# A change to a kernel

A Trainium2 kernel in raw Bass. Each change is traced through the code before it is run; then its result is given, and at the end why.

## The reference

~~~python
import numpy as np
import jax
import jax.numpy as jnp
def _softmax(x, axis=-1):
    return jax.nn.softmax(x, axis=axis)
def _gelu(x):
    return jax.nn.gelu(x, approximate=True)
def _silu(x):
    return jax.nn.silu(x)
def _sigmoid(x):
    return jax.nn.sigmoid(x)
def _layernorm(x, axis=-1, eps=1e-05):
    m = jnp.mean(x, axis=axis, keepdims=True)
    v = jnp.var(x, axis=axis, keepdims=True)
    return (x - m) / jnp.sqrt(v + eps)
def _scatter_add(tgt, idx, src, axis=0):
    return tgt.at[idx].add(src)
def _segment_sum(src, seg, n):
    return jax.ops.segment_sum(src, seg, n)
kernel_name = 'mk_rec_standalone_d1_rec_r8_6679c5'
def setup_inputs(seed: int=0):
    np.random.seed(seed)
    _w = jnp.asarray
    def _rec_inputs():
        import jax
        import jax.numpy as jnp
        _rk = jax.random.key(seed)
        r_x = 0.00021031 + 1.00007 * jax.random.normal(jax.random.fold_in(_rk, 1), (2048, 64, 128), jnp.float32)
        return r_x
    r_x = _rec_inputs()
    def _L0_rec_setup():
        import jax, jax.numpy as jnp
        import numpy as np
        NUM_FEATURES = 64
        _IU, _JU = np.triu_indices(NUM_FEATURES, k=1)
        key = jax.random.key(seed)
        x = jax.random.normal(key, (512, NUM_FEATURES, 128), dtype=jnp.float32)
        return {'x': x}
    _L0_rec_all = _L0_rec_setup()
    _L0_rec_in = {k: v for k, v in _L0_rec_all.items() if k in ()}
    del _L0_rec_all
    return {'r_x': r_x}
def reference(r_x):
    import jax
    import jax.numpy as jnp
    def _L0_rec_ref(x):
        import jax, jax.numpy as jnp
        import numpy as np
        NUM_FEATURES = 64
        _IU, _JU = np.triu_indices(NUM_FEATURES, k=1)
        gram = jnp.einsum('bfd,bgd->bfg', x, x)
        return gram[:, _IU, _JU]
    y = _L0_rec_ref(r_x)
    return y
_drawn_inputs = setup_inputs
def setup_inputs(seed=0):
    import zlib
    import numpy as np
    out = dict(_drawn_inputs(seed))
    spreads = {}
    factors = {}
    for name, (base, spread) in spreads.items():
        noise = np.random.default_rng([zlib.crc32(name.encode()), seed]).standard_normal(out[name].shape)
        drawn = base * np.exp(spread * noise) if base else spread * noise
        out[name] = jnp.asarray(drawn.astype(out[name].dtype))
    for name, factor in factors.items():
        out[name] = (out[name] * factor).astype(out[name].dtype)
    return out
~~~

## The kernel

This version passes the check below.

~~~python
def build(nc, x, out):
    import concourse.bass as bass
    import concourse.mybir as mybir
    from contextlib import ExitStack
    fp32 = mybir.dt.float32
    ALU = mybir.AluOpType
    P = 128
    BLK = 32
    B, F, D = x.shape
    NOUT = out.shape[1]
    HF = F // 2
    FPP = 8
    UB = P * FPP // F
    HP = P // 2
    UNITS = B // UB
    PAIRS = UB // 2
    GU = BLK // PAIRS
    GROUPS = UNITS // GU
    SG = 2
    SU = SG * GU
    STORES = GROUPS // SG
    XS, TS, XTS, GS, QS = 8, 4, 4, 4, 2
    BODY = QS * SU
    TURNS = UNITS // BODY
    BG = BODY // GU
    PBODY = 2 * GU
    STEP = TS // 2
    PTURNS = UNITS // PBODY
    assert BODY % XS == BODY % XTS == PBODY % XS == PBODY % XTS == PBODY % GS == 2 * PBODY % TS == 0
    assert PBODY % STEP == 0
    assert UNITS == TURNS * BODY == PTURNS * PBODY
    N0 = sum(F - 1 - i for i in range(HF))
    N1 = NOUT - N0
    SQ = HF * F + HF
    def rows_of(half, first, end):
        return [(half, i, min(2, end - i)) for i in range(first, end, 2)]
    UPPER = rows_of(0, 0, HF - 2) + [(0, HF - 2, 1), (0, HF - 1, 1)]
    LOWER = rows_of(1, 0, HF - 2) + [(1, HF - 2, 1)]
    FIRST = rows_of(0, 0, 9)
    REST = rows_of(0, 9, HF)
    MIXED = [piece for pair in zip(REST, LOWER) for piece in pair] + LOWER[len(REST):]
    NF, NP = len(FIRST), len(MIXED)
    FIRST_AT = {5: (0, 1), 7: (2, 3), 9: (4,)}
    x_units = x.rearrange("(u b) (g t) d -> u (b g) (t d)", b=UB, t=FPP)
    out_stores = out.rearrange("(s g b h) n -> s h b g n", g=SG, b=BLK, h=2)
    with ExitStack() as ctx:
        def sb(name, shape):
            return ctx.enter_context(nc.sbuf_tensor(name, shape, fp32))
        def sem(name):
            return ctx.enter_context(nc.semaphore(name))
        x_sb = sb("x_sb", [P, XS, FPP * D])
        xt_sb = sb("xt_sb", [P, XTS, UB * F])
        gram_sb = sb("gram_sb", [P, 2, F, BLK])
        square = sb("square", [P, QS, SG, SQ])
        upper = sb("upper", [P, QS, SG, N0])
        lower = sb("lower", [P, QS, SG, N1])
        ident = sb("ident", [P, P])
        xt_ps = ctx.enter_context(nc.psum_tensor("xt_ps", [P, TS, FPP, HP], fp32))
        gram_ps = ctx.enter_context(nc.psum_tensor("gram_ps", [P, GS, F, PAIRS], fp32))
        ident_zeroed = sem("ident_zeroed")
        ident_ready = sem("ident_ready")
        padded = sem("padded")
        loaded = [sem(f"loaded{s}") for s in range(XS)]
        begun = sem("begun")
        transposed = sem("transposed")
        moved = sem("moved")
        grams = sem("grams")
        evicted = sem("evicted")
        swapped = sem("swapped")
        packed = sem("packed")
        packed_first = sem("packed_first")
        packed_up = sem("packed_up")
        packed_low = [sem(f"packed_low{a}") for a in range(SG)]
        stored = [sem(f"stored{s}") for s in range(QS)]
        stored_last = sem("stored_last")
        block = ctx.enter_context(nc.Block())
        def known(turn):
            return isinstance(turn, int)
        def turns(eng, body):
            body(0)
            with eng.Fori(1, TURNS) as turn:
                body(turn)
        def store_half(eng, done, turn, s, g0, g1, half):
            p0, rows, cols = ((0, upper, slice(0, N0)), (HF, lower, slice(N0, NOUT)))[half]
            for h in range(2):
                q0 = h * F + p0
                eng.dma_start(out_stores[turn * QS + s, h, :, g0:g1, cols],
                              rows[q0:q0 + BLK, s, g0:g1, :]).then_inc(done, 16)
        def pack(eng, copy, done, before, s, g0, g1, pieces, only=None):
            for n, (half, i, count) in enumerate(pieces):
                if only is not None and n not in only:
                    continue
                rows, j0 = ((upper, 0), (lower, HF))[half]
                same = [m for m in range(n) if pieces[m][0] == half]
                if same:
                    eng.wait_ge(done, before + same[-1] + 1)
                width = F - 1 - j0 - i
                at = sum(F - 1 - j0 - r for r in range(i))
                start = (s * SG + g0) * SQ + (j0 + i + 1) * HF + i
                src = bass.AP(square[:, :, :, :].tensor, start,
                              [[QS * SG * SQ, P], [SQ, g1 - g0], [HF + 1, count], [HF, width]])
                dst = rows[:, s, g0:g1, at:at + count * width].rearrange("p a (r j) -> p a r j", r=count)
                copy(dst, src).then_inc(done, 1)
        @block.gpsimd
        def _(pool):
            nc.gpsimd.memset(ident[:, :], 0.0).then_inc(ident_zeroed, 1)
            pool.wait_ge(ident_zeroed, 1)
            nc.gpsimd.affine_select(out=ident[:, :], in_=ident[:, :], compare_op=ALU.not_equal, fill=1.0,
                                    base=0, pattern=[[-1, P]], channel_multiplier=1).then_inc(ident_ready, 1)
            pool.wait_ge(padded, 1)
            for n in range(STORES - 1):
                turn, s = n // QS, n % QS
                pool.wait_ge(swapped, (n + 1) * SG)
                if turn > 0:
                    pool.wait_ge(stored[s], turn * 64)
                pack(pool, nc.gpsimd.tensor_copy, packed, n * NP, s, 0, SG, MIXED)
                pool.wait_ge(packed, (n + 1) * NP)
                pool.wait_ge(packed_first, (n + 1) * NF)
                for half in range(2):
                    store_half(pool, stored[s], turn, s, 0, SG, half)
            pool.wait_ge(swapped, GROUPS - 1)
            pool.wait_ge(stored[QS - 1], (TURNS - 1) * 64)
            pack(pool, nc.gpsimd.tensor_copy, packed, (STORES - 1) * NP, QS - 1, 0, SG - 1, REST)
        @block.sync
        def _(sp):
            def body(turn):
                for k in range(BODY):
                    if not (known(turn) and k < XS):
                        sp.wait_ge(transposed, 2 * (turn * BODY + k - XS + 1))
                    sp.dma_start(x_sb[:, k % XS, :], x_units[turn * BODY + k]).then_inc(loaded[k % XS], 16)
            turns(sp, body)
            t, s = TURNS - 1, QS - 1
            sp.wait_ge(packed_low[0], len(LOWER))
            store_half(sp, stored_last, t, s, 0, 1, 1)
            sp.wait_ge(packed, (STORES - 1) * NP + len(REST))
            sp.wait_ge(packed_first, STORES * NF)
            store_half(sp, stored_last, t, s, 0, 1, 0)
            sp.wait_ge(packed_low[1], len(LOWER))
            store_half(sp, stored_last, t, s, 1, 2, 1)
            sp.wait_ge(packed_up, len(UPPER))
            store_half(sp, stored_last, t, s, 1, 2, 0)
            for s in range(QS):
                sp.wait_ge(stored[s], 64 * (TURNS - (s == QS - 1)))
            sp.wait_ge(stored_last, 64 * SG)
        @block.tensor
        def _(pe):
            def transpose_unit(turn, k):
                pe.wait_ge(loaded[k % XS], 16 * (turn * (PBODY // XS) + k // XS + 1))
                if not (known(turn) and turn * 2 * PBODY + 2 * k < TS):
                    pe.wait_ge(moved, turn * 2 * PBODY + 2 * k + 2 - TS)
                pe.sem_inc(begun, 1)
                for t in range(FPP):
                    for half in range(2):
                        p0 = half * HP
                        last = nc.tensor.transpose(xt_ps[:, (2 * k + half) % TS, t, :],
                                                   x_sb[p0:p0 + HP, k % XS, t * D:(t + 1) * D],
                                                   ident[p0:p0 + HP, p0:p0 + HP])
                        if t == FPP - 1:
                            last.then_inc(transposed, 1)
            def gram_unit(turn, k):
                pe.wait_ge(moved, 2 * (turn * PBODY + k + 1))
                if not (known(turn) and turn * PBODY + k < GS):
                    pe.wait_ge(evicted, turn * PBODY + k - GS + 1)
                for m in range(PAIRS):
                    for h in range(2):
                        xb = xt_sb[:, k % XTS, (2 * m + h) * F:(2 * m + h + 1) * F]
                        last = nc.tensor.matmul(gram_ps[h * F:(h + 1) * F, k % GS, :, m], xb, xb,
                                                start=True, stop=True)
                last.then_inc(grams, 1)
            def body(turn):
                for k0 in range(0, PBODY, STEP):
                    for k in range(k0, k0 + STEP):
                        transpose_unit(turn, k)
                    if not (known(turn) and turn * PBODY + k0 < STEP):
                        for k in range(k0 - STEP, k0):
                            gram_unit(turn, k)
            pe.wait_ge(ident_ready, 1)
            body(0)
            with pe.Fori(1, PTURNS) as turn:
                body(turn)
            for k in range(PBODY - STEP, PBODY):
                gram_unit(PTURNS - 1, k)
        @block.scalar
        def _(act):
            def move_half(turn, k, half):
                act.wait_ge(transposed, 2 * (turn * BODY + k) + half + 1)
                if half == 0 and not (known(turn) and turn * BODY + k < XTS):
                    act.wait_ge(grams, turn * BODY + k - XTS + 1)
                dst = xt_sb[:, k % XTS, half * HP * FPP:(half + 1) * HP * FPP].rearrange("d (c t) -> d c t", t=FPP)
                nc.scalar.copy(dst, xt_ps[:, (2 * k + half) % TS, :, :].rearrange("d t c -> d c t")).then_inc(moved, 1)
            def pack_first(turn, n, g1, only=None):
                if known(turn) and turn * QS + n < 0:
                    return
                act.wait_ge(padded, 1)
                act.wait_ge(swapped, (turn * QS + n) * SG + g1)
                if not (known(turn) and turn + n // QS == 0):
                    act.wait_ge(stored[n % QS], 64 * (turn + n // QS))
                pack(act, nc.scalar.copy, packed_first, (turn * QS + n) * NF, n % QS, 0, g1, FIRST, only)
            def body(turn):
                for k in range(BODY):
                    for half in range(2):
                        move_half(turn, k, half)
                    for behind, only in FIRST_AT.items():
                        if k % SU == behind % SU:
                            pack_first(turn, k // SU - 1 - behind // SU, SG, only)
            body(0)
            body(1)
            with act.Fori(2, TURNS) as turn:
                body(turn)
            t, s = TURNS - 1, QS - 1
            pack_first(t, s - 1, SG, FIRST_AT[9])
            act.wait_ge(swapped, GROUPS - 1)
            act.wait_ge(stored[s], t * 64)
            pack(act, nc.scalar.copy, packed_low[0], 0, s, 0, 1, LOWER)
            pack_first(t, s, 1)
            act.wait_ge(swapped, GROUPS)
            pack(act, nc.scalar.copy, packed_low[1], 0, s, 1, 2, LOWER)
        @block.vector
        def _(dve):
            nc.vector.memset(square[:, :, :, HF * F:SQ], 0.0).then_inc(padded, 1)
            def evict_unit(turn, k):
                dve.wait_ge(grams, turn * BODY + k + 1)
                g = k // GU
                if k % GU == 0 and not (known(turn) and turn * BG + g < 2):
                    dve.wait_ge(swapped, turn * BG + g - 1)
                m = k % GU * PAIRS
                nc.vector.tensor_copy(gram_sb[:, g % 2, :, m:m + PAIRS], gram_ps[:, k % GS, :, :]).then_inc(evicted, 1)
            def swap_group(turn, g):
                for u in range(GU):
                    evict_unit(turn, g * GU + u)
                dve.wait_ge(evicted, (turn * BG + g + 1) * GU)
                s, a = g // SG, g % SG
                if a == 0 and not (known(turn) and turn == 0):
                    dve.wait_ge(packed, (turn * QS + s - QS + 1) * NP)
                    dve.wait_ge(packed_first, (turn * QS + s - QS + 1) * NF)
                nc.vector.transpose(square[:, s, a, 0:HF * F].rearrange("p (j i) -> p j i", j=F),
                                    gram_sb[:, g % 2, :, :]).then_inc(swapped, 1)
            def body(turn):
                for g in range(BG):
                    swap_group(turn, g)
            body(0)
            with dve.Fori(1, TURNS) as turn:
                body(turn)
            dve.wait_ge(padded, 1)
            dve.wait_ge(swapped, GROUPS)
            dve.wait_ge(stored[QS - 1], (TURNS - 1) * 64)
            pack(dve, nc.vector.tensor_copy, packed_up, 0, QS - 1, SG - 1, SG, UPPER)
_IN = "r_x"
def kernel(**inputs):
    import numpy as np
    import concourse.bacc as bacc
    from concourse import mybir
    from concourse.bass_utils import run_bass_kernel_spmd
    a = np.ascontiguousarray(inputs[_IN])
    batches, features, _ = a.shape
    nc = bacc.Bacc("TRN2", target_bir_lowering=False, num_devices=1)
    x = nc.dram_tensor("x", a.shape, mybir.dt.float32, kind="ExternalInput").ap()
    out = nc.dram_tensor("out", (batches, features * (features - 1) // 2), mybir.dt.float32,
                         kind="ExternalOutput").ap()
    build(nc, x, out)
    r = run_bass_kernel_spmd(nc, [{"x": a}], core_ids=[0])
    return r.results[0]["out"]
~~~

## The check

Each version is built for the chip and then run in the instruction-level simulator with its race detector on. The run must end, and the outputs must be finite and agree with the reference within bounds. A version can fail by a data race, a semaphore race, a deadlock, NaN or inf, wrong values, a read of memory that it has not written, or a refusal by the build. The simulator fills memory that was never written with NaN and refuses most reads of bytes that still belong to an earlier tile. The race detector takes semaphore waits and drains, with what follows from them, as order. Queue order serves between TensorE's matmuls and transposes, except in the row-tile case below; on another engine it does not order a compute instruction's write after an earlier compute instruction's read, whatever the distance. It also counts as data races, when nothing orders them, two engines on one PSUM bank and 32-partition quadrant, reads included; two matmuls from different row tiles of one tiling mode into one bank and quadrant; and two Pool instructions in which different Q7 cores both read or both write the same 16 partitions, the cores being counted from each operand's start partition. A wait on an engine's compute instruction covers its earlier compute instructions. Most reads of SBUF or PSUM bytes last written under another tensor's name are refused, padding included.

## Change 1, to the kernel above

~~~diff
--- before.py
+++ after.py
@@ -11,7 +11,8 @@
     HF = F // 2
     FPP = 8
     UB = P * FPP // F
-    HP = P // 2
+    Q = 4
+    HP = P // Q
     UNITS = B // UB
     PAIRS = UB // 2
     GU = BLK // PAIRS
@@ -19,14 +20,14 @@
     SG = 2
     SU = SG * GU
     STORES = GROUPS // SG
-    XS, TS, XTS, GS, QS = 8, 4, 4, 4, 2
+    XS, TS, XTS, GS, QS = 8, 2, 4, 4, 2
     BODY = QS * SU
     TURNS = UNITS // BODY
     BG = BODY // GU
     PBODY = 2 * GU
-    STEP = TS // 2
+    STEP = TS
     PTURNS = UNITS // PBODY
-    assert BODY % XS == BODY % XTS == PBODY % XS == PBODY % XTS == PBODY % GS == 2 * PBODY % TS == 0
+    assert BODY % XS == BODY % XTS == PBODY % XS == PBODY % XTS == PBODY % GS == PBODY % TS == 0
     assert PBODY % STEP == 0
     assert UNITS == TURNS * BODY == PTURNS * PBODY
     N0 = sum(F - 1 - i for i in range(HF))
@@ -55,7 +56,7 @@
         upper = sb("upper", [P, QS, SG, N0])
         lower = sb("lower", [P, QS, SG, N1])
         ident = sb("ident", [P, P])
-        xt_ps = ctx.enter_context(nc.psum_tensor("xt_ps", [P, TS, FPP, HP], fp32))
+        xt_ps = ctx.enter_context(nc.psum_tensor("xt_ps", [P, Q, TS, FPP, HP], fp32))
         gram_ps = ctx.enter_context(nc.psum_tensor("gram_ps", [P, GS, F, PAIRS], fp32))
         ident_zeroed = sem("ident_zeroed")
         ident_ready = sem("ident_ready")
@@ -126,7 +127,7 @@
             def body(turn):
                 for k in range(BODY):
                     if not (known(turn) and k < XS):
-                        sp.wait_ge(transposed, 2 * (turn * BODY + k - XS + 1))
+                        sp.wait_ge(transposed, Q * (turn * BODY + k - XS + 1))
                     sp.dma_start(x_sb[:, k % XS, :], x_units[turn * BODY + k]).then_inc(loaded[k % XS], 16)
             turns(sp, body)
             t, s = TURNS - 1, QS - 1
@@ -144,21 +145,23 @@
             sp.wait_ge(stored_last, 64 * SG)
         @block.tensor
         def _(pe):
-            def transpose_unit(turn, k):
-                pe.wait_ge(loaded[k % XS], 16 * (turn * (PBODY // XS) + k // XS + 1))
-                if not (known(turn) and turn * 2 * PBODY + 2 * k < TS):
-                    pe.wait_ge(moved, turn * 2 * PBODY + 2 * k + 2 - TS)
+            def transpose_step(turn, k0):
+                for k in range(k0, k0 + STEP):
+                    pe.wait_ge(loaded[k % XS], 16 * (turn * (PBODY // XS) + k // XS + 1))
+                if not (known(turn) and turn * PBODY + k0 == 0):
+                    pe.wait_ge(moved, turn * PBODY + k0)
                 pe.sem_inc(begun, 1)
-                for t in range(FPP):
-                    for half in range(2):
-                        p0 = half * HP
-                        last = nc.tensor.transpose(xt_ps[:, (2 * k + half) % TS, t, :],
-                                                   x_sb[p0:p0 + HP, k % XS, t * D:(t + 1) * D],
-                                                   ident[p0:p0 + HP, p0:p0 + HP])
-                        if t == FPP - 1:
-                            last.then_inc(transposed, 1)
+                for k in range(k0, k0 + STEP):
+                    for t in range(FPP):
+                        for q in range(Q):
+                            p0 = q * HP
+                            last = nc.tensor.transpose(xt_ps[:, q, k % TS, t, :],
+                                                       x_sb[p0:p0 + HP, k % XS, t * D:(t + 1) * D],
+                                                       ident[p0:p0 + HP, p0:p0 + HP])
+                            if t == FPP - 1:
+                                last.then_inc(transposed, 1)
             def gram_unit(turn, k):
-                pe.wait_ge(moved, 2 * (turn * PBODY + k + 1))
+                pe.wait_ge(moved, turn * PBODY + k + 1)
                 if not (known(turn) and turn * PBODY + k < GS):
                     pe.wait_ge(evicted, turn * PBODY + k - GS + 1)
                 for m in range(PAIRS):
@@ -169,8 +172,7 @@
                 last.then_inc(grams, 1)
             def body(turn):
                 for k0 in range(0, PBODY, STEP):
-                    for k in range(k0, k0 + STEP):
-                        transpose_unit(turn, k)
+                    transpose_step(turn, k0)
                     if not (known(turn) and turn * PBODY + k0 < STEP):
                         for k in range(k0 - STEP, k0):
                             gram_unit(turn, k)
@@ -182,12 +184,12 @@
                 gram_unit(PTURNS - 1, k)
         @block.scalar
         def _(act):
-            def move_half(turn, k, half):
-                act.wait_ge(transposed, 2 * (turn * BODY + k) + half + 1)
-                if half == 0 and not (known(turn) and turn * BODY + k < XTS):
+            def move_unit(turn, k):
+                act.wait_ge(transposed, Q * (turn * BODY + (k // STEP + 1) * STEP))
+                if not (known(turn) and turn * BODY + k < XTS):
                     act.wait_ge(grams, turn * BODY + k - XTS + 1)
-                dst = xt_sb[:, k % XTS, half * HP * FPP:(half + 1) * HP * FPP].rearrange("d (c t) -> d c t", t=FPP)
-                nc.scalar.copy(dst, xt_ps[:, (2 * k + half) % TS, :, :].rearrange("d t c -> d c t")).then_inc(moved, 1)
+                dst = xt_sb[:, k % XTS, :].rearrange("d (q c t) -> d q c t", q=Q, t=FPP)
+                nc.scalar.copy(dst, xt_ps[:, :, k % TS, :, :].rearrange("d q t c -> d q c t")).then_inc(moved, 1)
             def pack_first(turn, n, g1, only=None):
                 if known(turn) and turn * QS + n < 0:
                     return
@@ -198,8 +200,7 @@
                 pack(act, nc.scalar.copy, packed_first, (turn * QS + n) * NF, n % QS, 0, g1, FIRST, only)
             def body(turn):
                 for k in range(BODY):
-                    for half in range(2):
-                        move_half(turn, k, half)
+                    move_unit(turn, k)
                     for behind, only in FIRST_AT.items():
                         if k % SU == behind % SU:
                             pack_first(turn, k // SU - 1 - behind // SU, SG, only)
~~~

### Trace

1. The hunks in order.
- Constants: `Q = 4`, `HP = P // Q` = 32.
- Constants: `TS` 4 -> 2 and `STEP = TS` = 2 (still 2). The assert loses its factor of 2.
- PSUM: `xt_ps` becomes `[P, Q, TS, FPP, HP]`.
- SP: the `transposed` wait counts 4 per unit.
- PE: `transpose_unit` becomes `transpose_step`, with two `loaded` waits, one `moved` wait and one `begun` increment, then 64 transposes over four 32-row tiles. `gram_unit` counts `moved` by unit.
- PE body: it calls the step function.
- ACT: `move_half` becomes `move_unit`, one copy over all four q, waiting for a whole step. The ACT body calls it once per unit.

2. Constants. UB = 16, UNITS = 128, PAIRS = 8, GU = 4, GROUPS = 32, SU = 8, BODY = 16, TURNS = 8, PBODY = 8, PTURNS = 16. The asserts hold: 16%8, 16%4, 8%8, 8%4, 8%4 and 8%2 are all 0, and 128 = 8*16 = 16*8. `HP` is used only in `xt_ps` and the transposes, so nothing else shifts.

3. PSUM size and banks. `xt_ps` takes 4*2*8*32*4 = 8192 bytes per partition, four banks. The old one was 4*8*64*4 = 8192. `gram_ps` is 4*64*8*4 = 8192. The total is 16384, exactly the eight banks. In `xt_ps` the q step is 2*8*32*4 = 2048 bytes, so q is the bank, and slots k%2 = 0 and 1 are the two 1 KiB halves of that bank. A transpose output is 32 fp32 = 128 bytes inside one bank.

4. Do different row tiles write one bank? Tile q reads `x_sb[32q:32q+32]` with `ident[32q:32q+32, 32q:32q+32]` and writes `xt_ps[:, q, ...]`, bank q only. The Trainium skill, on PSUM, says that TensorE writes from different row tiles into one bank and quadrant collide. Here each bank has one row tile for the whole run. The grams contract over all 128 rows and write the other four banks. No conflict.

5. Are the operands legal? Starts are 0, 32, 64 and 96, with 32 rows each. The skill's TensorE page names row positions 0/32/64/96 and measures four row tiles of K=32. In is [32,128], out [128,32], identity [32,32] with the diagonal inside it, since `affine_select` fills the full 128 diagonal. Everything is fp32. Whether the builder has its own objection to start 96 cannot be read here; the stated hardware rule allows it.

6. Do the flags clear something live? Each transpose may clear the bits of bank q. The skill says that only bits are cleared, not data, and nothing accumulates in that bank. Slot 0's data survives transposes into slot 1.

7. Both slots share a bank. Can ACT read slot 0 while PE writes slot 1? `act.wait_ge(transposed, Q * (turn * BODY + (k // STEP + 1) * STEP))`: for k=0 and k=1 it is 8, and for k=2 it is 16. PE issues four increments per unit, at t=7 for each q, so 8 is reached only after unit 1's last transpose. The copy of unit 0 therefore starts after both units are written. Middle trip: turn=3, k=6 gives 4*(48+8)=224, the end of unit 55. Last: turn 7, k=15 gives 4*128 = 512, the total. Closed in this direction.

8. Can PE start the next step while ACT reads? `pe.wait_ge(moved, turn * PBODY + k0)`: the step of units 2,3 waits for 2, and units 8,9 (turn 1, k0=0) for 8. Those are all copies before the step, in ACT order with one increment each. Step 0 writes untouched banks. The wait stands before `pe.sem_inc(begun, 1)`, which precedes every transpose of the step, so tiles 1 to 3 are behind it as well as tile 0. Closed.

9. Could an increment from one row tile meet a wait meant for another? SP waits for 4*(u-7) after single units, so unit u-7's fourth increment matters. If tile 0 of the next unit could complete ahead of tile 3 of this one, the wait would be unsafe. The skill's TensorE page states that MATMULs start and complete in program order, including across tiles, and the check says that a wait on an instruction covers its earlier ones. The four increments come in order q=0..3, so the value 4n is unit n-1's q=3. All of them come from one engine. Closed.

10. `loaded` waits: 16*(turn+1) for slots k and k+1, all 0..7 within PBODY=8. SP reloads slot k%8 after unit u-8 is transposed. For u=8 the wait is 4*(8-8+1) = 4, unit 0 complete. For u=127 it is 480, unit 119. PE's two waits cover both units that the step reads. Since SP runs ahead by up to eight units and a step needs two, no cycle arises.

11. Layout of the move. The source dims are d,q,c,t with steps 512,1,32; the destination `(q c t)` puts element (32q+c)*8+t. With p = b*8+g = 32q+c, that is b*64+g*8+t = b*64+f. `gram_unit` reads `(2m+h)*F` onwards, which matches. The size is 4*32*8 = 1024 = UB*F. Partition plus three free dims is the form that `pack` already gives ACT. A read spanning several banks is allowed by the skill's page on advanced details; ScalarE may read fp32 PSUM.

12. `xt_sb` hazards. `gram_unit` waits for `moved` >= unit+1: unit 0 waits 1; turn 1, k=-2 waits 7 (unit 6, slot 2, and -2%4=2); the tail k=7 at turn 15 waits 128. ACT waits `grams` >= unit-3 before reusing slot unit%4, e.g. unit 4 waits 1. Every copy now has that wait, where only half 0 had it before. Gram results do not cross banks.

13. Is there a cycle? PE order is T(0,1), T(2,3), G(0,1), T(4,5), G(2,3). T(k0) needs `moved` k0; ACT unit k0-1 needs T(k0-2), already issued, and `grams` k0-4, issued earlier. ACT unit k0+1 needs `grams` k0-2, that is G(k0-4,k0-3), which stands before T(k0). The new whole-step wait asks only for transposes whose own `moved` wait excludes that step. No loop.

14. ACT's packing adds waits. At k=13 it waits `swapped` 2, needing units 0..7 evicted; G(6,7) follows T(8,9), which needs `moved` 8, while 14 units are already moved. DVE, swapping group 2n, waits for `packed_first` of store n-2, finished after ACT unit 8n+1. That unit needs T(8n,8n+1) and `grams` 8n-2; the grams' `evicted` waits reach only to units DVE has evicted before that swap. The tail packs follow the last move. Nothing blocks.

15. Weighing. No fault found. The riskiest new access is ACT's read of four banks whose other halves PE also writes; it closes by the whole-step `transposed` wait on one side and `pe.wait_ge(moved, turn * PBODY + k0)` on the other. What remains is a build objection to row position 96, or stricter treatment of cross-tile completion. The forecast is a pass.

Verdict before the run: it passes the check (chance of passing: 87 in 100).

### Result

The version passed the check. It also gave the right result on a Trainium2 chip.

## Why change 1 passed

A near version failed with a data race:

~~~text
PsumBankConflict: PSUM bank conflict (core 0): PE WRITE(xt_ps) and the earlier Activation READ(xt_ps) both use PSUM bank 0, partitions 0-31, and nothing orders them: the earlier instruction is Activation instruction #1 and engine PE is only synchronized with Activation instructions through #0.
Prior Instruction I-2117 : ACT TensorCopy wait:S[transposed]>=4 out=[dt.float32@xt_sb_set:[[4096, 128], [1, 1024]]] in=[dt.float32@xt_ps_set:[[2048, 128], [512, 4], [1, 32], [32, 8]]]  update:S[moved]++1
[cut]
~~~

From that version to this one:

~~~diff
--- before.py
+++ after.py
@@ -146,17 +146,19 @@
         @block.tensor
         def _(pe):
-            def transpose_unit(turn, k):
-                pe.wait_ge(loaded[k % XS], 16 * (turn * (PBODY // XS) + k // XS + 1))
-                if not (known(turn) and turn * PBODY + k < TS):
-                    pe.wait_ge(moved, turn * PBODY + k - TS + 1)
+            def transpose_step(turn, k0):
+                for k in range(k0, k0 + STEP):
+                    pe.wait_ge(loaded[k % XS], 16 * (turn * (PBODY // XS) + k // XS + 1))
+                if not (known(turn) and turn * PBODY + k0 == 0):
+                    pe.wait_ge(moved, turn * PBODY + k0)
                 pe.sem_inc(begun, 1)
-                for t in range(FPP):
-                    for q in range(Q):
-                        p0 = q * HP
-                        last = nc.tensor.transpose(xt_ps[:, q, k % TS, t, :],
-                                                   x_sb[p0:p0 + HP, k % XS, t * D:(t + 1) * D],
-                                                   ident[p0:p0 + HP, p0:p0 + HP])
-                        if t == FPP - 1:
-                            last.then_inc(transposed, 1)
+                for k in range(k0, k0 + STEP):
+                    for t in range(FPP):
+                        for q in range(Q):
+                            p0 = q * HP
+                            last = nc.tensor.transpose(xt_ps[:, q, k % TS, t, :],
+                                                       x_sb[p0:p0 + HP, k % XS, t * D:(t + 1) * D],
+                                                       ident[p0:p0 + HP, p0:p0 + HP])
+                            if t == FPP - 1:
+                                last.then_inc(transposed, 1)
             def gram_unit(turn, k):
                 pe.wait_ge(moved, turn * PBODY + k + 1)
@@ -171,6 +173,5 @@
             def body(turn):
                 for k0 in range(0, PBODY, STEP):
-                    for k in range(k0, k0 + STEP):
-                        transpose_unit(turn, k)
+                    transpose_step(turn, k0)
                     if not (known(turn) and turn * PBODY + k0 < STEP):
                         for k in range(k0 - STEP, k0):
@@ -185,5 +186,5 @@
         def _(act):
             def move_unit(turn, k):
-                act.wait_ge(transposed, Q * (turn * BODY + k + 1))
+                act.wait_ge(transposed, Q * (turn * BODY + (k // STEP + 1) * STEP))
                 if not (known(turn) and turn * BODY + k < XTS):
                     act.wait_ge(grams, turn * BODY + k - XTS + 1)
~~~

The riskiest place is `xt_ps`. Each q fills one 2 KiB bank, and both unit slots (`k % TS`) share it as 1 KiB halves. ACT reading one slot while PE writes the other is therefore a conflict even though the bytes differ. The skill's PSUM page gives the rule: access is guarded by bank and quadrant, not address.

The near version's message shows it. An ACT read of all four banks waits only for `transposed` >= 4, which is unit 0, and PE writes bank 0 with no order after that read. The PE write is not named by unit; likely it is a transpose of unit 1, since `turn * PBODY + k < TS` skips the `moved` wait there.

The passing version shuts both directions. `act.wait_ge(transposed, Q * (turn * BODY + (k // STEP + 1) * STEP))` makes the copy of unit 0 wait for 8, when both units are written. `pe.wait_ge(moved, turn * PBODY + k0)` keeps the next step back until both earlier copies are done.

Two row tiles writing one bank would also collide, by the same page. Here row tile q writes only bank q of `xt_ps`, and the full-height grams use the four other banks. The kernel also gave the right result on a chip.

The trace in hindsight. The forecast was right. Steps 7 and 8 decided it, closing the shared bank in both directions; step 4 closed the row-tile conflict.

Step 12 is false in "Every copy now has that wait": the guard `turn * BODY + k < XTS` skips it for units 0 to 3, whose slots are still unused, so nothing is lost. Step 9 is off by one in "unit u-7's fourth increment matters": the value 4*(u-7) is the fourth increment of unit u-8, counted from 0, as step 10 and the end of step 9 have it; the conclusion stands.

The result settles the doubts in steps 5 and 15: the builder accepts row position 96, and completion across the four tiles satisfies the checker. No step rested on left-out lines.

To carry over. When a PSUM tensor is re-laid so that row tiles get a bank each, check which double-buffer slots now share a bank, and order reader against writer per bank in both directions: the reader after every write of the step, the next step's writes after every read.
